# A change to a kernel

A Trainium2 kernel in Tile for eight cores. Each change is traced through the code before it is run; then its result is given, and at the end why.

## The inputs

From the reference program:

~~~python
kernel_name = 'mk_seq_preln_d1_jaxref_r4_b9e82a'
~~~

The reference program's inputs, by name, type and shape, before any split over the cores:

~~~text
L0_attn_qz: bfloat16 [4, 1024, 256]
L0_attn_ternary_factor_u: bfloat16 [1024, 256]
L0_attn_ternary_factor_v: bfloat16 [1024, 256]
L0_ffn_wq: bfloat16 [256, 256]
L0_ffn_wk: bfloat16 [256, 256]
L0_ffn_wv: bfloat16 [256, 256]
L0_ffn_wo: bfloat16 [256, 256]
L0_ffn_w1: bfloat16 [256, 1024]
L0_ffn_w2: bfloat16 [1024, 256]
L0_ffn_w3: bfloat16 [256, 1024]
L0_ffn_attn_norm_w: bfloat16 [256]
L0_ffn_ff_norm_w: bfloat16 [256]
L0_ffn_moe_norm_w: bfloat16 [256]
L0_ffn_router_w: bfloat16 [256, 8]
L0_ffn_ew1: bfloat16 [8, 256, 256]
L0_ffn_ew2: bfloat16 [8, 256, 256]
L0_ffn_ew3: bfloat16 [8, 256, 256]
~~~

## The kernel

This version passes the check below. Parts that the changes do not touch are left out, as marked.

~~~python
import ml_dtypes
import numpy as np
import concourse.bass as bass
from concourse import mybir
from concourse.replica_groups import get_cc_xor_peer_info
BF = mybir.dt.bfloat16
F32 = mybir.dt.float32
ACTF = mybir.ActivationFunctionType
OP = mybir.AluOpType
AX = mybir.AxisListType
EPS = 1e-5
NEG = -30000.0
SAFE = (75.0 / (0.25 * 256.0 * 1.03)) ** 2
def input_shard_spec():
    return {
        "L0_attn_qz": (("core_a", "core_b"), None, None),
        "L0_attn_ternary_factor_u": ("hbm", None),
        "L0_attn_ternary_factor_v": ("hbm", None),
    }
def _tables():
    kc = np.zeros((128, 1024), np.float32)
    qc = np.zeros((2, 128, 512), np.float32)
    for i in range(4):
        kc[32 * i + 16, :] = 1.0
        for j in range(4):
            kc[32 * i + 17 + j, 512 + 128 * j : 512 + 128 * (j + 1)] = 1.0
            qc[0, 32 * i + 17 + j, 128 * j : 128 * (j + 1)] = NEG
    mask = np.where(np.arange(128)[None, :] > np.arange(128)[:, None], NEG, 0.0)
    b16 = ml_dtypes.bfloat16
    return kc, qc.astype(b16), mask.astype(b16)
def kernel(tc, ins, outs):
# ... lines 32 to 43 left out
    with ExitStack() as es:
        sb = es.enter_context(tc.sbuf_pool(name="sb", bufs=1))
        wk = es.enter_context(tc.sbuf_pool(name="wk", bufs=4))
        ps_ctx = tc.psum_pool(name="ps", bufs=1)
        ps = ps_ctx.__enter__()
        def psF():
            return ps.tile([128, 1024], F32, name="F", tag="F", bufs=3)
        def psT():
            return ps.tile([128, 8, 128], BF, name="T", tag="F", bufs=3)
        def psT_f32():
            return ps.tile([128, 512], F32, name="Tf", tag="F", bufs=3)
        def psA():
            return ps.tile([128, 512], F32, name="A", tag="A", bufs=1)
        def psB():
            return ps.tile([128, 512], F32, name="B", tag="B", bufs=1)
        half = nc.sync.partition_id() % 2
        xl = sb.tile([128, 8, 256], BF, name="xl")
        xv = x[0].rearrange("(j two p) d -> two p j d", two=2, p=128)
        uf = sb.tile([128, 4, 256], BF, name="uf")
        vf = sb.tile([128, 4, 256], BF, name="vf")
# ... lines 64 to 68 left out
        recv = sb.tile([128, 8, 256], BF, name="recv")
        gath = sb.tile([128, 7, 4, 256], BF, name="gath")
        ident = sb.tile([128, 128], BF, name="ident")
# ... lines 72 to 74 left out
        mhalf = sb.tile([128, 4], F32, name="mhalf")
        nc.vector.memset(mhalf[:], -0.5)
        def rsqrt(o, i, scale, n):
            nc.gpsimd.tensor_scalar(o, i, scale, EPS, OP.mult, OP.add)
            nc.gpsimd.tensor_tensor(o, o, mhalf[:, 0:n], OP.pow)
        def ln_stats(src, mv):
            st = wk.tile([128, 6], F32, name="bn")
            nc.vector.bn_stats(out=st[:], in_=src)
            nc.vector.bn_aggr(out=mv, in_=st[:])
        fT = {}
        fTt = sb.tile([128, 2, 2, 512], BF, name="fTt", tag="r12")
        for nm, src in (("u", uf), ("v", vf)):
# ... lines 87 to 93 left out
        z = sb.tile([128, 8, 256], BF, name="z", tag="r4")
        mv1 = sb.tile([128, 8, 2], F32, name="mv1")
        rs1 = sb.tile([128, 8], F32, name="rs1")
        nm1 = sb.tile([128, 8], F32, name="nm1")
        zT = sb.tile([128, 2, 1024], BF, name="zT", tag="r5")
# ... lines 99 to 118 left out
        def late(ins_):
            tc.add_manual_dep(ins_.ins, xd.ins.name,
                              mybir.DependencyInfo(mybir.DependencyClass.Sync, mybir.DependencyReason.DATA),
                              reason="weights after the tokens")
        def wload(name, k, n, t=None):
            if t is None:
                t = sb.tile([128, k, n], BF, name="w_" + name)
            late(nc.sync.dma_start(out=t[:, :, :], in_=ins["L0_ffn_" + name].rearrange("(k p) n -> p k n", p=128)))
            return t
        wqk = sb.tile([128, 2, 2, 256], BF, name="wqk", tag="r14")
# ... lines 129 to 132 left out
        kc = sb.tile([128, 512], BF, name="kc")
        late(nc.sync.dma_start(out=kc[:], in_=kc_d[:]))
        kb = sb.tile([128, 1], F32, name="kb")
        late(nc.sync.dma_start(out=kb[:], in_=kb_d[:]))
        qc = sb.tile([128, 512], BF, name="qc")
        late(nc.sync.dma_start(out=qc[:], in_=qc_d[bass.ds(half, 1)].rearrange("o p q -> (o p) q")))
        cmask = sb.tile([128, 128], BF, name="cmask")
        late(nc.sync.dma_start(out=cmask[:], in_=mk_d[:]))
        bones = sb.tile([128, 128], F32, name="bones")
        late(nc.sync.dma_start(out=bones[:], in_=bo_d[:]))
        identf = sb.tile([128, 128], F32, name="identf")
        late(nc.sync.dma_start(out=identf[:], in_=id_d[:]))
        ew = {}
        for nm in ("ew1", "ew3", "ew2"):
            t = sb.tile([128, 8, 2, 256], BF, name=nm)
            late(nc.sync.dma_start(out=t[:], in_=ins["L0_ffn_" + nm].rearrange("e (k p) n -> p e k n", p=128)))
            ew[nm] = t
        wop = sb.tile([128, 4, 256], BF, name="wop")
# ... lines 151 to 155 left out
        for nm in ("attn_norm_w", "ff_norm_w", "moe_norm_w"):
            t = sb.tile([128, 256], BF, name=nm)
            late(nc.sync.dma_start(out=t[:], in_=ins["L0_ffn_" + nm][:].partition_broadcast(128)))
            nw[nm] = t
        wqp = sb.tile([128, 2, 16, 32], BF, name="wqp")
        wkp = sb.tile([128, 2, 16, 32], BF, name="wkp")
# ... lines 162 to 166 left out
        def evict(o, i):
            cnt[0] += 1
            if cnt[0] % 2:
                nc.vector.tensor_copy(o, i)
            else:
                nc.scalar.copy(out=o, in_=i)
        UT = sb.tile([128, 4, 1024], BF, name="UT", tag="r1")
        VT = sb.tile([128, 4, 1024], BF, name="VT", tag="r2")
        Ut = sb.tile([128, 4, 8, 128], BF, name="Ut", tag="r3")
        Vt = sb.tile([128, 4, 8, 128], BF, name="Vt", tag="r9")
        def proj(dst, nm, hp, eng):
            F = psF()
            for n in range(2):
                for k in range(2):
                    nc.tensor.matmul(F[:, n * 512 : (n + 1) * 512], lhsT=fT[nm][:, k, hp * 128 : (hp + 1) * 128],
                                     rhs=zT[:, k, n * 512 : (n + 1) * 512], start=(k == 0), stop=(k == 1))
            if eng == "a":
                nc.scalar.copy(out=dst[:, hp, :], in_=F[:])
            else:
                nc.vector.tensor_copy(dst[:, hp, :], F[:])
        def projN(dst, nm, hp):
            F = psF()
            for t in range(8):
                for k in range(2):
                    nc.tensor.matmul(F[:, t * 128 : (t + 1) * 128], lhsT=zT[:, k, t * 128 : (t + 1) * 128],
                                     rhs=fT[nm][:, k, hp * 128 : (hp + 1) * 128], start=(k == 0), stop=(k == 1))
            nc.vector.tensor_copy(dst[:, hp, :, :].rearrange("p t r -> p (t r)"), F[:])
        v1T = sb.tile([128, 4, 1024], BF, name="v1T", tag="r7")
        v2T = sb.tile([128, 4, 1024], BF, name="v2T", tag="r8")
        part1 = sb.tile([128, 1024], F32, name="part1", tag="r6")
        pairs = []
        for hp in range(4):
            for ti, th in enumerate((1, 0)):
                order = (0, 2, 4, 6) if ti == 0 else (4, 6, 0, 2)
                for pos, st in enumerate(order):
                    pairs.append((hp, th, st, ti, pos))
        live, sgT, acc = {}, {}, {}
        def do_F(p, j):
            hp, th, st, ti, pos = pairs[p]
            F = psF()
# ... lines 207 to 211 left out
            if j == 0:
                live[p] = wk.tile([128, 2, 2, 512], BF, name="sg", tag="sg", bufs=4)
            sg = live[p]
            nc.scalar.activation(sg[:, j, :, :].rearrange("p a t -> p (a t)"), F[:], ACTF.Sigmoid, scale=1.0 / 1024.0)
            if j == 1:
                t = wk.tile([128, 2, 2, 4, 128], BF, name="sgT", tag="sgT", bufs=3)
# ... lines 218 to 220 left out
        def do_v2(p):
            hp, th, st, ti, pos = pairs[p]
            if pos == 0:
                acc["v2"] = psA()
            A = acc["v2"]
            for j in range(2):
                for a in range(2):
                    nc.tensor.matmul(A[a * 64 : (a + 1) * 64, :], lhsT=Ut[:, hp, st + j, a * 64 : a * 64 + 64],
                                     rhs=live[p][:, j, a, :], start=(pos == 0 and j == 0), stop=(pos == 3 and j == 1))
            if pos == 3:
                nc.vector.tensor_copy(v2T[:, hp, th * 512 : (th + 1) * 512], A[:])
        def do_v1(p):
# ... lines 233 to 235 left out
            B = acc["v1"]
# ... lines 237 to 248 left out
        Gs = sb.tile([128, 8, 256], BF, name="Gs", tag="r10")
        xg = sb.tile([128, 8, 256], F32, name="xg", tag="r11")
        xr = xg
        x2 = sb.tile([128, 8, 256], F32, name="x2", tag="r1")
        def do_G(t0):
            G = ps.tile([128, 2, 256], F32, name="G", tag="F", bufs=3)
            for i in range(2):
                n = 0
                for src, fac in ((v1T, uf), (v2T, vf)):
                    for hp in range(4):
                        nc.tensor.matmul(G[:, i, :], lhsT=src[:, hp, (t0 + i) * 128 : (t0 + i + 1) * 128],
                                         rhs=fac[:, hp, :], start=(n == 0), stop=(n == 7))
                        n += 1
            sl = slice(t0, t0 + 2)
            nc.scalar.activation(Gs[:, sl, :], G[:], ACTF.Copy, scale=1.0 / 1024.0)
            dst, addend = (x2, xr) if t0 < 4 else (xg, xl)
            nc.vector.scalar_tensor_tensor(out=dst[:, sl, :], in0=G[:], scalar=1.0 / 1024.0, in1=addend[:, sl, :],
                                           op0=OP.mult, op1=OP.add)
        def send(src_q):
            for arm in tc.SwitchCoreId([mybir.EngineType.Pool]):
                pr = get_cc_xor_peer_info(arm.logical, 1, node_id_4=arm.node_id_4)
                cc.remote_dma(recv[:, 4 * (1 - src_q) : 4 * (1 - src_q) + 4, :], Gs[:, 4 * src_q : 4 * src_q + 4, :],
                              remote_sem=cc.sems[src_q], pid=pr.peer_pid, routing_id=pr.peer_routing_id,
                              dma_engine_mask=pr.peer_dma_mask)
        flag = sb.tile([128, 1], mybir.dt.int32, name="flag")
        gsum = sb.tile([128, 4], F32, name="gsum")
        def bound():
            for g in range(4):
                gq = psT_f32()
                for w, wt in enumerate((wqp, wkp)):
                    for k in range(2):
                        wg = wt[:, k, 4 * g : 4 * g + 4, :].rearrange("p h d -> p (h d)")
                        nc.tensor.matmul(gq[:, w * 128 : (w + 1) * 128], lhsT=wg, rhs=wg, start=(k == 0), stop=(k == 1))
                gm = wk.tile([128, 128], F32, name="gm", tag="gm", bufs=1)
                nc.vector.tensor_tensor(gm[:], gq[:, 0:128], bones[:], OP.mult)
                nc.vector.tensor_tensor(gm[:], gm[:], gq[:, 128:256], OP.mult)
                nc.vector.tensor_reduce(gsum[:, g : g + 1], gm[:], AX.X, OP.add)
            gq = psT_f32()
            nc.tensor.matmul(gq[:, 0:4], lhsT=bones[:], rhs=gsum[:], start=True, stop=True)
            gmx = sb.tile([128, 1], F32, name="gmx")
            nc.vector.tensor_reduce(gmx[:], gq[:, 0:4], AX.X, OP.max)
            gq = psT_f32()
            nc.tensor.matmul(gq[0:1, 0:128], lhsT=gmx[:], rhs=identf[:], start=True, stop=True)
            nc.vector.tensor_reduce(gmx[0:1, :], gq[0:1, 0:128], AX.X, OP.max)
            nc.vector.tensor_scalar(gmx[0:1, :], gmx[0:1, :], SAFE, None, OP.is_le)
            nc.vector.tensor_scalar(flag[0:1, :], gmx[0:1, :], -1.0, 1.0, OP.mult, OP.add)
        LAG = 3
        NP = len(pairs)
        extra = {}
        for hp in range(1, 4):
            b0 = 8 * (hp - 1)
            extra[b0 + 2] = lambda hp=hp: proj(UT, "u", hp, "v")
            extra[b0 + 3] = lambda hp=hp: proj(VT, "v", hp, "v")
            extra[b0 + 5] = lambda hp=hp: projN(Ut, "u", hp)
            extra[b0 + 6] = lambda hp=hp: projN(Vt, "v", hp)
        extra[NP - 6] = bound
        with tc.manual_schedule(engines={mybir.EngineType.PE, mybir.EngineType.SP}):
            proj(UT, "u", 0, "v")
            proj(VT, "v", 0, "a")
            for p in range(NP + LAG):
                if p < NP:
                    do_F(p, 0)
                    do_F(p, 1)
                if p == 0:
                    projN(Ut, "u", 0)
                if p == 1:
                    projN(Vt, "v", 0)
                if p in extra:
                    extra[p]()
                if p == NP - 1:
                    warm = sb.tile([128, 1], BF, name="warm")
# ... lines 320 to 322 left out
                if p >= LAG:
                    do_v1(p - LAG)
                if p == NP:
                    do_G(4)
                if p == NP + 1:
                    do_G(6)
        w1 = wload("w1", 2, 1024)
        w3 = wload("w3", 2, 1024)
        w2 = wload("w2", 8, 256)
        cc = es.enter_context(
            tc.collective(replica_groups=[list(range(8))], shared_outs=[recv[:], gath[:]], sems=4)
        )
        send(1)
        cc.wait_inc(cc.sems[1], 16, acquire=[recv[:, 0:4, :]])
        for i in range(2):
            nc.gpsimd.tensor_tensor(xr[:, 2 * i : 2 * i + 2, :], xl[:, 2 * i : 2 * i + 2, :],
                                    recv[:, 2 * i : 2 * i + 2, :], OP.add)
        with tc.manual_schedule(engines={mybir.EngineType.PE}):
            do_G(0)
            do_G(2)
        send(0)
        cc.wait_inc(cc.sems[0], 16, acquire=[recv[:, 4:8, :]])
        ps_ctx.__exit__(None, None, None)
        ps = es.enter_context(tc.psum_pool(name="ps2", bufs=1, reuse_waits="tile"))
        def psS():
            return ps.tile([128, 512], F32, name="S", tag="S", bufs=6)
        def psT():
            return ps.tile([128, 8, 128], BF, name="T", tag="S", bufs=6)
        def psA():
            return ps.tile([128, 512], F32, name="A", tag="A", bufs=1)
        def psB():
            return ps.tile([128, 512], F32, name="B", tag="B", bufs=1)
        z2 = sb.tile([128, 8, 256], BF, name="z2", tag="r4")
        z2f = sb.tile([128, 4, 256], F32, name="z2f", tag="r6")
        z2l = sb.tile([128, 4, 256], BF, name="z2l", tag="r13")
        mv2 = sb.tile([128, 8, 2], F32, name="mv2")
        rs2 = sb.tile([128, 8], F32, name="rs2")
        z2T = sb.tile([128, 2, 1024], BF, name="z2T", tag="r5")
        z2lT = sb.tile([128, 2, 512], BF, name="z2lT", tag="r14")
        KT = sb.tile([128, 4, 1024], BF, name="KT", tag="r2")
        QT = sb.tile([128, 4, 512], BF, name="QT", tag="r12")
        vp = sb.tile([128, 8, 16, 32], BF, name="vp", tag="r9")
        nc.gpsimd.memset(vp[:], 1.0)
        nm2 = sb.tile([128, 4], F32, name="nm2")
        zs = [0]
        def ln2(t0):
            sl = slice(t0, t0 + 2)
            if t0 >= 4:
                nc.vector.tensor_tensor(x2[:, sl, :], xg[:, sl, :], recv[:, sl, :], OP.add)
            for t in (t0, t0 + 1):
                ln_stats(x2[:, t, :], mv2[:, t, :])
            rsqrt(rs2[:, sl], mv2[:, sl, 1], 1.0, 2)
            if t0 < 4:
                nc.vector.scalar_tensor_tensor(out=nm2[:, sl], in0=mv2[:, sl, 0], scalar=-1.0, in1=rs2[:, sl],
                                               op0=OP.mult, op1=OP.mult)
            tp = psT()
            for i in range(2):
                t = t0 + i
                nc.vector.tensor_scalar(z2[:, t, :], x2[:, t, :], mv2[:, t, 0:1], rs2[:, t : t + 1],
                                        OP.subtract, OP.mult)
                for k in range(2):
                    nc.tensor.transpose(tp[:, 2 * k + i, :], z2[:, t, k * 128 : (k + 1) * 128], ident[:])
            nc.vector.tensor_copy(z2T[:, :, t0 * 128 : (t0 + 2) * 128],
                                  tp[:, 0:4, :].rearrange("p (k i) s -> p k (i s)", k=2))
            if t0 < 4:
                for t in (t0, t0 + 1):
                    nc.scalar.activation(z2f[:, t, :], x2[:, t, :], ACTF.Identity, bias=nm2[:, t : t + 1],
                                         scale=rs2[:, t : t + 1])
                nc.vector.tensor_tensor(z2l[:, sl, :], z2f[:, sl, :], z2[:, sl, :], OP.subtract)
        def qproj():
            for g in range(4):
                F = psS()
                for k in range(2):
                    nc.tensor.matmul(F[:], lhsT=wqp[:, k, 4 * g : 4 * g + 4, :].rearrange("p h d -> p (h d)"),
                                     rhs=z2T[:, k, 0:512], start=(k == 0), stop=(k == 1))
                nc.vector.tensor_tensor(QT[:, g, :], F[:], qc[:], OP.add)
        def kproj(hh):
            for g in range(4):
                F = psS()
                for k in range(2):
                    nc.tensor.matmul(F[:], lhsT=wkp[:, k, 4 * g : 4 * g + 4, :].rearrange("p h d -> p (h d)"),
                                     rhs=z2T[:, k, hh * 512 : (hh + 1) * 512], start=(k == 0), stop=(k == 1))
                if hh == 0:
                    nc.scalar.activation(KT[:, g, 0:512], F[:], ACTF.Identity, bias=kb[:])
                else:
                    nc.vector.tensor_tensor(KT[:, g, 512:1024], F[:], kc[:], OP.add)
        def vproj(t0):
            F = psS()
            for i in range(2):
                for k in range(2):
                    nc.tensor.matmul(F[:, i * 256 : (i + 1) * 256], lhsT=z2T[:, k, (t0 + i) * 128 : (t0 + i + 1) * 128],
                                     rhs=wv[:, k, :], start=(k == 0), stop=(k == 1))
            nc.scalar.copy(out=vp[:, t0 : t0 + 2, :, 0:16], in_=F[:].rearrange("p (i h d) -> p i h d", i=2, d=16))
        def lowT():
            tp = psT()
            for k in range(2):
                for i in range(4):
                    nc.tensor.transpose(tp[:, 4 * k + i, :], z2l[:, i, k * 128 : (k + 1) * 128], ident[:])
            nc.vector.tensor_copy(z2lT[:], tp[:].rearrange("p (k i) s -> p k (i s)", k=2))
        gbc = sb.tile([128, 8, 512], BF, name="gbc", tag="r8")
        gateb = sb.tile([128, 4, 8], BF, name="gateb")
        def router():
            lg = psS()
            for i in range(4):
                n = 0
                for src in (z2T, z2lT):
                    for k in range(2):
                        nc.tensor.matmul(lg[:, i * 8 : (i + 1) * 8], lhsT=src[:, k, i * 128 : (i + 1) * 128], rhs=rw[:, k, :],
                                         start=(n == 0), stop=(n == 3))
                        n += 1
            lgv = lg[:, 0:32].rearrange("p (i e) -> p i e", e=8)
            lmax = sb.tile([128, 4], F32, name="lmax")
            nc.vector.tensor_reduce(lmax[:], lgv, AX.X, OP.max)
            ev = sb.tile([128, 4, 8], F32, name="ev")
            nc.vector.tensor_tensor(ev[:], lgv, lmax[:].unsqueeze(2).to_broadcast([128, 4, 8]), OP.subtract)
            nc.scalar.activation(ev[:], ev[:], ACTF.Exp)
            esum = sb.tile([128, 4], F32, name="esum")
            nc.vector.tensor_reduce(esum[:], ev[:], AX.X, OP.add)
            nc.vector.reciprocal(esum[:], esum[:])
            top = sb.tile([128, 4, 8], F32, name="top")
            rep = sb.tile([128, 4, 8], F32, name="rep")
            for i in range(4):
                nc.vector.max(out=top[:, i, :], in_=ev[:, i, :])
            nc.vector.memset(top[:, :, 2:8], -5.0)
            for i in range(4):
                nc.vector.match_replace(out=rep[:, i, :], in_to_replace=top[:, i, :], in_values=ev[:, i, :], imm_value=0.0)
            gate = sb.tile([128, 4, 8], F32, name="gate")
            nc.vector.tensor_tensor(gate[:], ev[:], rep[:], OP.subtract)
            nc.vector.tensor_tensor(gateb[:], gate[:], esum[:].unsqueeze(2).to_broadcast([128, 4, 8]), OP.mult)
        def gates():
            for e in range(8):
                gp = psS()
                for i in range(4):
                    nc.tensor.matmul(gp[:, i * 128 : (i + 1) * 128], lhsT=gateb[:, i, e : e + 1].to_broadcast([128, 128]),
                                     rhs=ident[:], start=True, stop=True)
                nc.scalar.activation(gbc[:, e, :], gp[:], ACTF.Copy, scale=0.5)
        def row_maxima():
            mx = wk.tile([128, 4, 2, 16], F32, name="mx", tag="mx", bufs=1)
            mpad = wk.tile([128, 16, 32], BF, name="mpad", tag="mpad", bufs=1)
            nc.vector.memset(mpad[:], 0.0)
            for j in range(4):
                n = (j + 1) * 128
                for h in range(16):
                    g, i = h // 4, h % 4
                    for w in range(2):
                        F = psS()
                        nc.tensor.matmul(F[:, 0:n], lhsT=QT[32 * i : 32 * i + 32, g, j * 128 : (j + 1) * 128],
                                         rhs=KT[32 * i : 32 * i + 32, g, w * 512 : w * 512 + n],
                                         start=True, stop=(w == 1), tile_position=(32 * i, 0))
                        if w == 0:
                            nc.tensor.matmul(F[:, j * 128 : n], lhsT=ident[:], rhs=cmask[:], start=False, stop=True,
                                             skip_group_check=True)
                        nc.vector.tensor_reduce(mx[:, j, w, h : h + 1], F[:, 0:n], AX.X, OP.max)
                nc.vector.tensor_tensor(mx[:, j, 0, :], mx[:, j, 0, :], mx[:, j, 1, :], OP.max)
                nc.vector.tensor_scalar(mpad[:, :, 16], mx[:, j, 0, :], -1.0, None, OP.mult)
                tp = psT()
                for g in range(4):
                    nc.tensor.transpose(tp[:, g, :], mpad[:, 4 * g : 4 * g + 4, :].rearrange("p h d -> p (h d)"), ident[:])
                nc.vector.tensor_tensor(QT[:, :, j * 128 : (j + 1) * 128], QT[:, :, j * 128 : (j + 1) * 128],
                                        tp[:, 0:4, :], OP.add)
        oT = sb.tile([128, 4, 512], BF, name="oT", tag="r10")
        shuf = [16 + i if i < 16 else i for i in range(32)]
        pvs, Ps = {}, {}
        def att_S(st):
            hf, g, j = st
            q0 = 256 * hf
            lo = max(128 * j, q0)
            n = q0 + 256 - lo
            F = [psS() for _ in range(4)]
            for w in range(2):
                kt = 4 * w + j
                for i in range(4):
                    nc.tensor.matmul(F[i][:, w * 256 : w * 256 + n],
                                     lhsT=KT[32 * i : 32 * i + 32, g, kt * 128 : (kt + 1) * 128],
                                     rhs=QT[32 * i : 32 * i + 32, g, lo : lo + n],
                                     start=True, stop=True, tile_position=(32 * i, 0))
            P = wk.tile([128, 4, 2, 256], BF, name="P", tag="sg", bufs=4)
            for i in range(4):
                nc.scalar.activation(P[:, i, :, 0:n], F[i][:].rearrange("p (w n) -> p w n", w=2)[:, :, 0:n],
                                     ACTF.Exp, scale=0.25)
            if lo == 128 * j:
                nc.gpsimd.affine_select(out=P[:, :, 0, 0:128], in_=P[:, :, 0, 0:128],
                                        pattern=[[0, 4], [1, 128]], compare_op=OP.is_ge, fill=0.0,
                                        base=0, channel_multiplier=-1)
            Ps[st] = P
        def att_PV(st):
            hf, g, j = st
            q0 = 256 * hf
            lo = max(128 * j, q0)
            n = q0 + 256 - lo
            if j == 0:
                pvs[0] = psA()
            pv, P = pvs[0], Ps.pop(st)
            for w in (1, 0):
                kt = 4 * w + j
                for i in range(4):
                    nc.tensor.matmul(pv[32 * i : 32 * i + 32, lo - q0 : 256], lhsT=vp[:, kt, 4 * g + i, :],
                                     rhs=P[:, i, w, 0:n], start=(j == 0 and w == 1), stop=True,
                                     tile_position=(0, 32 * i), skip_group_check=True)
            if j == 2 * hf + 1:
                sm = wk.tile([128, 256], F32, name="sm", tag="sm", bufs=2)
                nc.vector.stream_shuffle(sm[:], pv[:, 0:256], shuf)
                rc = wk.tile([128, 256], F32, name="rc", tag="rc", bufs=2)
                nc.vector.reciprocal(rc[:], sm[:])
                nc.vector.tensor_tensor(oT[:, g, q0 : q0 + 256], pv[:, 0:256], rc[:], OP.mult)
        def rms_scale(src):
            junk = wk.tile([128, 256], BF, name="junk", tag="junk", bufs=2)
            ss = wk.tile([128, 1], F32, name="ss", tag="ss", bufs=4)
            nc.scalar.activation(junk[:], src, ACTF.Square, accum_out=ss[:])
            rs = wk.tile([128, 1], F32, name="rs", tag="rs", bufs=4)
            rsqrt(rs[:], ss[:], 1.0 / 256.0, 1)
            return rs
        def glu(wa, wb, rhs, dst):
            H = [psS(), psS()]
            for w, wt in enumerate((wa, wb)):
                for m in range(2):
                    for k in range(2):
                        nc.tensor.matmul(H[w][:, m * 256 : (m + 1) * 256], lhsT=wt(k, m), rhs=rhs(k),
                                         start=(k == 0), stop=(k == 1))
            th_ = wk.tile([128, 2, 256], BF, name="th_", tag="th_", bufs=2)
            nc.scalar.activation(th_[:].rearrange("p m n -> p (m n)"), H[0][:], ACTF.Tanh, scale=0.5)
            am = wk.tile([128, 2, 256], BF, name="am", tag="am", bufs=2)
            hv = [h[:].rearrange("p (m n) -> p m n", m=2) for h in H]
            nc.vector.scalar_tensor_tensor(out=am[:], in0=th_[:], scalar=1.0, in1=hv[0], op0=OP.add, op1=OP.mult)
            nc.vector.tensor_tensor(dst, am[:], hv[1], OP.mult)
        base = sb.tile([128, 4, 256], F32, name="base", tag="r11")
        hfl = sb.tile([128, 4, 256], F32, name="hfl", tag="r7")
        hb = sb.tile([128, 4, 256], BF, name="hb", tag="r13")
        hT = sb.tile([128, 2, 512], BF, name="hT", tag="r14")
        fg = sb.tile([128, 8, 512], BF, name="fg", tag="r3")
        ob = sb.tile([128, 4, 256], BF, name="ob")
        g2s, mos = {}, {}
        def exp_H(hf, e):
            q0 = 256 * hf
            gg = wk.tile([128, 2, 256], BF, name="gg", tag="gg", bufs=2)
            glu(lambda k, m: ew["ew1"][:, e, k, m * 128 : (m + 1) * 128],
                lambda k, m: ew["ew3"][:, e, k, m * 128 : (m + 1) * 128],
                lambda k: z2T[:, k, q0 : q0 + 256], gg[:])
            g2 = wk.tile([128, 2, 256], BF, name="g2", tag="g2", bufs=3)
            nc.gpsimd.tensor_tensor(g2[:], gg[:], gbc[:, e : e + 1, q0 : q0 + 256].to_broadcast([128, 2, 256]), OP.mult)
            g2s[hf, e] = g2
        def exp_O(hf, e):
            if e == 0:
                mos[0] = psB()
            mo, g2 = mos[0], g2s.pop((hf, e))
            for m in range(2):
                for i in range(2):
                    nc.tensor.matmul(mo[:, i * 256 : (i + 1) * 256], lhsT=g2[:, m, i * 128 : (i + 1) * 128],
                                     rhs=ew["ew2"][:, e, m, :], start=(e == 0 and m == 0 and i == 0),
                                     stop=(e == 7 and m == 1), skip_group_check=True)
            if e == 7:
                ms = wk.tile([128, 2, 256], F32, name="ms", tag="ms", bufs=1)
                nc.vector.tensor_copy(ms[:].rearrange("p i n -> p (i n)"), mo[:])
                for i in range(2):
                    t = 2 * hf + i
                    rs = rms_scale(ms[:, i, :])
                    nc.vector.scalar_tensor_tensor(out=base[:, t, :], in0=ms[:, i, :], scalar=rs[:],
                                                   in1=nw["moe_norm_w"][:], op0=OP.mult, op1=OP.mult)
                    nc.gpsimd.tensor_tensor(base[:, t, :], base[:, t, :], x2[:, t, :], OP.add)
        def dense_a(hf):
            q0 = 256 * hf
            ao = psS()
            for i in range(2):
                t = 2 * hf + i
                for g in range(4):
                    nc.tensor.matmul(ao[:, i * 256 : (i + 1) * 256], lhsT=oT[:, g, t * 128 : (t + 1) * 128],
                                     rhs=wop[:, g, :], start=(g == 0), stop=(g == 3))
                rs = rms_scale(ao[:, i * 256 : (i + 1) * 256])
                tm = wk.tile([128, 256], F32, name="tm", tag="tm", bufs=2)
                nc.vector.scalar_tensor_tensor(out=tm[:], in0=ao[:, i * 256 : (i + 1) * 256], scalar=rs[:],
                                               in1=nw["attn_norm_w"][:], op0=OP.mult, op1=OP.mult)
                nc.vector.tensor_tensor(hb[:, t, :], tm[:], z2f[:, t, :], OP.add)
                nc.gpsimd.tensor_tensor(hfl[:, t, :], tm[:], z2f[:, t, :], OP.add)
                nc.gpsimd.tensor_tensor(base[:, t, :], base[:, t, :], hfl[:, t, :], OP.add)
        def dense_t(hf):
            q0 = 256 * hf
            tp = psT()
            for i in range(2):
                for k in range(2):
                    nc.tensor.transpose(tp[:, 2 * k + i, :], hb[:, 2 * hf + i, k * 128 : (k + 1) * 128], ident[:])
            nc.vector.tensor_copy(hT[:, :, q0 : q0 + 256], tp[:, 0:4, :].rearrange("p (k i) s -> p k (i s)", k=2))
        def dense_h(hf, u):
            q0 = 256 * hf
            glu(lambda k, m: w1[:, k, (2 * u + m) * 128 : (2 * u + m + 1) * 128],
                lambda k, m: w3[:, k, (2 * u + m) * 128 : (2 * u + m + 1) * 128],
                lambda k: hT[:, k, q0 : q0 + 256], fg[:, 2 * u : 2 * u + 2, q0 : q0 + 256])
        def dense_o(hf, i):
            if i == 0:
                mos[1] = psB()
            fo = mos[1]
            t = 2 * hf + i
            for m in range(8):
                nc.tensor.matmul(fo[:, i * 256 : (i + 1) * 256], lhsT=fg[:, m, t * 128 : (t + 1) * 128],
                                 rhs=w2[:, m, :], start=(m == 0), stop=(m == 7))
            rs = wk.tile([128, 1], F32, name="rs", tag="rs", bufs=4)
            junk = wk.tile([128, 256], BF, name="junk", tag="junk", bufs=2)
            ss = wk.tile([128, 1], F32, name="ss", tag="ss", bufs=4)
            nc.scalar.activation(junk[:], fo[:, i * 256 : (i + 1) * 256], ACTF.Square, scale=0.5, accum_out=ss[:])
            rsqrt(rs[:], ss[:], 1.0 / 256.0, 1)
            tm = wk.tile([128, 256], F32, name="tm", tag="tm", bufs=2)
            nc.vector.scalar_tensor_tensor(out=tm[:], in0=fo[:, i * 256 : (i + 1) * 256], scalar=rs[:],
                                           in1=ffh[:], op0=OP.mult, op1=OP.mult)
            nc.vector.tensor_tensor(ob[:, t, :], tm[:], base[:, t, :], OP.add)
        ffh = sb.tile([128, 256], F32, name="ffh")
        nc.gpsimd.tensor_scalar(ffh[:], nw["ff_norm_w"][:], 0.5, None, OP.mult)
        ov = out.rearrange("b (j two p) d -> b two p j d", two=2, p=128)
        def gather(hf):
            sl = slice(2 * hf, 2 * hf + 2)
            total = 0
            for arm in tc.SwitchCoreId([mybir.EngineType.Pool]):
                r = arm.logical % 8
                if r:
                    pr = get_cc_xor_peer_info(arm.logical, r, node_id_4=arm.node_id_4)
                    cc.remote_dma(gath[:, r - 1, sl, :], ob[:, sl, :], remote_sem=cc.sems[2 + hf], pid=pr.peer_pid,
                                  routing_id=pr.peer_routing_id, dma_engine_mask=pr.peer_dma_mask)
                else:
                    n = sum(get_cc_xor_peer_info(arm.logical, q, node_id_4=arm.node_id_4).peer_dma_mask.bit_count()
                            for q in range(1, 8))
                    cc.wait_inc(cc.sems[2 + hf], n, acquire=[gath[:, :, sl, :]])
        ex = [(hf, e) for hf in (1, 0) for e in range(8)]
        done = [0]
        def expert_unit():
            n = done[0]
            done[0] += 1
            if n < 16:
                exp_H(*ex[n])
            if 1 <= n <= 16:
                exp_O(*ex[n - 1])
        pe = {mybir.EngineType.PE}
        with tc.manual_schedule(engines=pe):
            ln2(0)
            ln2(2)
            lowT()
            qproj()
            kproj(0)
# ... lines 658 to 660 left out
            gates()
            for _ in range(3):
                expert_unit()
            ln2(4)
            expert_unit()
            ln2(6)
            expert_unit()
            kproj(1)
            vproj(4)
            vproj(6)
        unsafe = nc.values_load(flag[0:1, 0:1], engines=[mybir.EngineType.PE, mybir.EngineType.DVE],
                                min_val=0, max_val=1)
        with tc.If(unsafe):
            row_maxima()
        steps1 = [(1, g, j) for g in range(4) for j in range(4)]
        steps0 = [(0, g, j) for g in range(4) for j in range(2)]
        with tc.manual_schedule(engines=pe):
            for n, st in enumerate(steps1):
                att_S(st)
                if n % 4 != 3:
                    expert_unit()
# ... lines 682 to 695 left out
            att_S(steps0[7])
            dense_o(1, 0)
            att_PV(steps0[6])
            dense_o(1, 1)
            att_PV(steps0[7])
        gather(1)
        with tc.manual_schedule(engines=pe):
# ... lines 703 to 706 left out
            for i in range(2):
                dense_o(0, i)
        gather(0)
        is0 = nc.sync.partition_id() == 0
        with tc.If(is0):
            for hf in (1, 0):
                sl = slice(2 * hf, 2 * hf + 2)
                nc.sync.dma_start(out=ov[0, 0][:, sl, :], in_=ob[:, sl, :])
                for r in range(1, 8):
                    nc.sync.dma_start(out=ov[r // 2, r % 2][:, sl, :], in_=gath[:, r - 1, sl, :])
~~~

## The check

Each version is built for the chip and then run in the instruction-level simulator with its race detector on. The run must end, and the outputs must be finite and agree with the reference within bounds. A version can fail by a data race, a semaphore race, a deadlock, NaN or inf, wrong values, a read of memory that it has not written, or a refusal by the build. The simulator fills memory that was never written with NaN and refuses most reads of bytes that still belong to an earlier tile. Tile gives a tile its slot at its first write; tiles of one tag take their slots in the order in which the code first writes them, while other ready work may be reordered; a deadlock over slots is found when the kernel is built.

## Change 1, to the kernel above

~~~diff
--- before.py
+++ after.py
@@ -191,6 +191,8 @@
                     nc.tensor.matmul(F[:, t * 128 : (t + 1) * 128], lhsT=zT[:, k, t * 128 : (t + 1) * 128],
                                      rhs=fT[nm][:, k, hp * 128 : (hp + 1) * 128], start=(k == 0), stop=(k == 1))
             nc.vector.tensor_copy(dst[:, hp, :, :].rearrange("p t r -> p (t r)"), F[:])
+        def natT(dst, src, hp):
+            nc.sync.dma_start_transpose(out=dst[:, hp, :, :], in_=src[:, hp, :])
         v1T = sb.tile([128, 4, 1024], BF, name="v1T", tag="r7")
         v2T = sb.tile([128, 4, 1024], BF, name="v2T", tag="r8")
         part1 = sb.tile([128, 1024], F32, name="part1", tag="r6")
@@ -272,26 +274,30 @@
                               dma_engine_mask=pr.peer_dma_mask)
         flag = sb.tile([128, 1], mybir.dt.int32, name="flag")
         gsum = sb.tile([128, 4], F32, name="gsum")
-        def bound():
-            for g in range(4):
+        gmx = sb.tile([128, 1], F32, name="gmx")
+        def bound(st):
+            if st < 2:
+                for g in (2 * st, 2 * st + 1):
+                    gq = psT_f32()
+                    for w, wt in enumerate((wqp, wkp)):
+                        for k in range(2):
+                            wg = wt[:, k, 4 * g : 4 * g + 4, :].rearrange("p h d -> p (h d)")
+                            nc.tensor.matmul(gq[:, w * 128 : (w + 1) * 128], lhsT=wg, rhs=wg, start=(k == 0),
+                                             stop=(k == 1))
+                    gm = wk.tile([128, 128], F32, name="gm", tag="gm", bufs=2)
+                    nc.vector.tensor_tensor(gm[:], gq[:, 0:128], bones[:], OP.mult)
+                    nc.vector.tensor_tensor(gm[:], gm[:], gq[:, 128:256], OP.mult)
+                    nc.vector.tensor_reduce(gsum[:, g : g + 1], gm[:], AX.X, OP.add)
+            elif st == 2:
                 gq = psT_f32()
-                for w, wt in enumerate((wqp, wkp)):
-                    for k in range(2):
-                        wg = wt[:, k, 4 * g : 4 * g + 4, :].rearrange("p h d -> p (h d)")
-                        nc.tensor.matmul(gq[:, w * 128 : (w + 1) * 128], lhsT=wg, rhs=wg, start=(k == 0), stop=(k == 1))
-                gm = wk.tile([128, 128], F32, name="gm", tag="gm", bufs=1)
-                nc.vector.tensor_tensor(gm[:], gq[:, 0:128], bones[:], OP.mult)
-                nc.vector.tensor_tensor(gm[:], gm[:], gq[:, 128:256], OP.mult)
-                nc.vector.tensor_reduce(gsum[:, g : g + 1], gm[:], AX.X, OP.add)
-            gq = psT_f32()
-            nc.tensor.matmul(gq[:, 0:4], lhsT=bones[:], rhs=gsum[:], start=True, stop=True)
-            gmx = sb.tile([128, 1], F32, name="gmx")
-            nc.vector.tensor_reduce(gmx[:], gq[:, 0:4], AX.X, OP.max)
-            gq = psT_f32()
-            nc.tensor.matmul(gq[0:1, 0:128], lhsT=gmx[:], rhs=identf[:], start=True, stop=True)
-            nc.vector.tensor_reduce(gmx[0:1, :], gq[0:1, 0:128], AX.X, OP.max)
-            nc.vector.tensor_scalar(gmx[0:1, :], gmx[0:1, :], SAFE, None, OP.is_le)
-            nc.vector.tensor_scalar(flag[0:1, :], gmx[0:1, :], -1.0, 1.0, OP.mult, OP.add)
+                nc.tensor.matmul(gq[:, 0:4], lhsT=bones[:], rhs=gsum[:], start=True, stop=True)
+                nc.vector.tensor_reduce(gmx[:], gq[:, 0:4], AX.X, OP.max)
+            else:
+                gq = psT_f32()
+                nc.tensor.matmul(gq[0:1, 0:128], lhsT=gmx[:], rhs=identf[:], start=True, stop=True)
+                nc.vector.tensor_reduce(gmx[0:1, :], gq[0:1, 0:128], AX.X, OP.max)
+                nc.vector.tensor_scalar(gmx[0:1, :], gmx[0:1, :], SAFE, None, OP.is_le)
+                nc.vector.tensor_scalar(flag[0:1, :], gmx[0:1, :], -1.0, 1.0, OP.mult, OP.add)
         LAG = 3
         NP = len(pairs)
         extra = {}
@@ -299,9 +305,13 @@
             b0 = 8 * (hp - 1)
             extra[b0 + 2] = lambda hp=hp: proj(UT, "u", hp, "v")
             extra[b0 + 3] = lambda hp=hp: proj(VT, "v", hp, "v")
-            extra[b0 + 5] = lambda hp=hp: projN(Ut, "u", hp)
-            extra[b0 + 6] = lambda hp=hp: projN(Vt, "v", hp)
-        extra[NP - 6] = bound
+            if hp == 2:
+                extra[b0 + 5] = lambda hp=hp: natT(Ut, UT, hp)
+            else:
+                extra[b0 + 5] = lambda hp=hp: projN(Ut, "u", hp)
+            extra[b0 + 6] = lambda hp=hp: natT(Vt, VT, hp)
+        for st, p in enumerate((25, 26, 27, 28)):
+            extra[p] = lambda st=st: bound(st)
         with tc.manual_schedule(engines={mybir.EngineType.PE, mybir.EngineType.SP}):
             proj(UT, "u", 0, "v")
             proj(VT, "v", 0, "a")
@@ -330,12 +340,14 @@
         w3 = wload("w3", 2, 1024)
         w2 = wload("w2", 8, 256)
         cc = es.enter_context(
-            tc.collective(replica_groups=[list(range(8))], shared_outs=[recv[:], gath[:]], sems=4)
+            tc.collective(replica_groups=[list(range(8))], shared_outs=[recv[:], gath[:]], sems=5)
         )
+        unsafe = nc.values_load(flag[0:1, 0:1], engines=[mybir.EngineType.PE, mybir.EngineType.DVE],
+                                min_val=0, max_val=1)
         send(1)
         cc.wait_inc(cc.sems[1], 16, acquire=[recv[:, 0:4, :]])
         for i in range(2):
-            nc.gpsimd.tensor_tensor(xr[:, 2 * i : 2 * i + 2, :], xl[:, 2 * i : 2 * i + 2, :],
+            nc.vector.tensor_tensor(xr[:, 2 * i : 2 * i + 2, :], xl[:, 2 * i : 2 * i + 2, :],
                                     recv[:, 2 * i : 2 * i + 2, :], OP.add)
         with tc.manual_schedule(engines={mybir.EngineType.PE}):
             do_G(0)
@@ -365,16 +377,13 @@
         nc.gpsimd.memset(vp[:], 1.0)
         nm2 = sb.tile([128, 4], F32, name="nm2")
         zs = [0]
-        def ln2(t0):
+        def ln2_stats(t0):
             sl = slice(t0, t0 + 2)
-            if t0 >= 4:
-                nc.vector.tensor_tensor(x2[:, sl, :], xg[:, sl, :], recv[:, sl, :], OP.add)
             for t in (t0, t0 + 1):
                 ln_stats(x2[:, t, :], mv2[:, t, :])
             rsqrt(rs2[:, sl], mv2[:, sl, 1], 1.0, 2)
-            if t0 < 4:
-                nc.vector.scalar_tensor_tensor(out=nm2[:, sl], in0=mv2[:, sl, 0], scalar=-1.0, in1=rs2[:, sl],
-                                               op0=OP.mult, op1=OP.mult)
+        def ln2_z(t0):
+            sl = slice(t0, t0 + 2)
             tp = psT()
             for i in range(2):
                 t = t0 + i
@@ -382,13 +391,22 @@
                                         OP.subtract, OP.mult)
                 for k in range(2):
                     nc.tensor.transpose(tp[:, 2 * k + i, :], z2[:, t, k * 128 : (k + 1) * 128], ident[:])
+            if t0 < 4:
+                nc.vector.scalar_tensor_tensor(out=nm2[:, sl], in0=mv2[:, sl, 0], scalar=-1.0, in1=rs2[:, sl],
+                                               op0=OP.mult, op1=OP.mult)
             nc.vector.tensor_copy(z2T[:, :, t0 * 128 : (t0 + 2) * 128],
                                   tp[:, 0:4, :].rearrange("p (k i) s -> p k (i s)", k=2))
-            if t0 < 4:
-                for t in (t0, t0 + 1):
-                    nc.scalar.activation(z2f[:, t, :], x2[:, t, :], ACTF.Identity, bias=nm2[:, t : t + 1],
-                                         scale=rs2[:, t : t + 1])
-                nc.vector.tensor_tensor(z2l[:, sl, :], z2f[:, sl, :], z2[:, sl, :], OP.subtract)
+        def ln2_low(t0):
+            sl = slice(t0, t0 + 2)
+            for t in (t0, t0 + 1):
+                nc.scalar.activation(z2f[:, t, :], x2[:, t, :], ACTF.Identity, bias=nm2[:, t : t + 1],
+                                     scale=rs2[:, t : t + 1])
+            nc.vector.tensor_tensor(z2l[:, sl, :], z2f[:, sl, :], z2[:, sl, :], OP.subtract)
+        def ln2_peer(t0):
+            sl = slice(t0, t0 + 2)
+            nc.vector.tensor_tensor(x2[:, sl, :], xg[:, sl, :], recv[:, sl, :], OP.add)
+            ln2_stats(t0)
+            ln2_z(t0)
         def qproj():
             for g in range(4):
                 F = psS()
@@ -449,8 +467,8 @@
             gate = sb.tile([128, 4, 8], F32, name="gate")
             nc.vector.tensor_tensor(gate[:], ev[:], rep[:], OP.subtract)
             nc.vector.tensor_tensor(gateb[:], gate[:], esum[:].unsqueeze(2).to_broadcast([128, 4, 8]), OP.mult)
-        def gates():
-            for e in range(8):
+        def gates(es_):
+            for e in es_:
                 gp = psS()
                 for i in range(4):
                     nc.tensor.matmul(gp[:, i * 128 : (i + 1) * 128], lhsT=gateb[:, i, e : e + 1].to_broadcast([128, 128]),
@@ -481,7 +499,6 @@
                 nc.vector.tensor_tensor(QT[:, :, j * 128 : (j + 1) * 128], QT[:, :, j * 128 : (j + 1) * 128],
                                         tp[:, 0:4, :], OP.add)
         oT = sb.tile([128, 4, 512], BF, name="oT", tag="r10")
-        shuf = [16 + i if i < 16 else i for i in range(32)]
         pvs, Ps = {}, {}
         def att_S(st):
             hf, g, j = st
@@ -520,11 +537,13 @@
                                      rhs=P[:, i, w, 0:n], start=(j == 0 and w == 1), stop=True,
                                      tile_position=(0, 32 * i), skip_group_check=True)
             if j == 2 * hf + 1:
-                sm = wk.tile([128, 256], F32, name="sm", tag="sm", bufs=2)
-                nc.vector.stream_shuffle(sm[:], pv[:, 0:256], shuf)
-                rc = wk.tile([128, 256], F32, name="rc", tag="rc", bufs=2)
-                nc.vector.reciprocal(rc[:], sm[:])
-                nc.vector.tensor_tensor(oT[:, g, q0 : q0 + 256], pv[:, 0:256], rc[:], OP.mult)
+                pT = wk.tile([128, 8, 32], F32, name="pT", tag="pT", bufs=2)
+                nc.vector.transpose(pT[:].rearrange("p c r -> p (c r)"), pv[:, 0:256])
+                rc = wk.tile([128, 8], F32, name="rc", tag="rc", bufs=2)
+                nc.vector.reciprocal(rc[:], pT[:, :, 16])
+                oN = wk.tile([128, 8, 32], BF, name="oN", tag="oN", bufs=2)
+                nc.vector.tensor_tensor(oN[:], pT[:], rc[:].unsqueeze(2).to_broadcast([128, 8, 32]), OP.mult)
+                nc.vector.transpose(oT[:, g, q0 : q0 + 256], oN[:].rearrange("p c r -> p (c r)"))
         def rms_scale(src):
             junk = wk.tile([128, 256], BF, name="junk", tag="junk", bufs=2)
             ss = wk.tile([128, 1], F32, name="ss", tag="ss", bufs=4)
@@ -554,7 +573,7 @@
         g2s, mos = {}, {}
         def exp_H(hf, e):
             q0 = 256 * hf
-            gg = wk.tile([128, 2, 256], BF, name="gg", tag="gg", bufs=2)
+            gg = wk.tile([128, 2, 256], BF, name="gg", tag="gg", bufs=3)
             glu(lambda k, m: ew["ew1"][:, e, k, m * 128 : (m + 1) * 128],
                 lambda k, m: ew["ew3"][:, e, k, m * 128 : (m + 1) * 128],
                 lambda k: z2T[:, k, q0 : q0 + 256], gg[:])
@@ -581,15 +600,15 @@
                     nc.gpsimd.tensor_tensor(base[:, t, :], base[:, t, :], x2[:, t, :], OP.add)
         def dense_a(hf):
             q0 = 256 * hf
-            ao = psS()
             for i in range(2):
                 t = 2 * hf + i
+                ao = psS()
                 for g in range(4):
-                    nc.tensor.matmul(ao[:, i * 256 : (i + 1) * 256], lhsT=oT[:, g, t * 128 : (t + 1) * 128],
+                    nc.tensor.matmul(ao[:, 0:256], lhsT=oT[:, g, t * 128 : (t + 1) * 128],
                                      rhs=wop[:, g, :], start=(g == 0), stop=(g == 3))
-                rs = rms_scale(ao[:, i * 256 : (i + 1) * 256])
+                rs = rms_scale(ao[:, 0:256])
                 tm = wk.tile([128, 256], F32, name="tm", tag="tm", bufs=2)
-                nc.vector.scalar_tensor_tensor(out=tm[:], in0=ao[:, i * 256 : (i + 1) * 256], scalar=rs[:],
+                nc.vector.scalar_tensor_tensor(out=tm[:], in0=ao[:, 0:256], scalar=rs[:],
                                                in1=nw["attn_norm_w"][:], op0=OP.mult, op1=OP.mult)
                 nc.vector.tensor_tensor(hb[:, t, :], tm[:], z2f[:, t, :], OP.add)
                 nc.gpsimd.tensor_tensor(hfl[:, t, :], tm[:], z2f[:, t, :], OP.add)
@@ -607,69 +626,75 @@
                 lambda k, m: w3[:, k, (2 * u + m) * 128 : (2 * u + m + 1) * 128],
                 lambda k: hT[:, k, q0 : q0 + 256], fg[:, 2 * u : 2 * u + 2, q0 : q0 + 256])
         def dense_o(hf, i):
-            if i == 0:
-                mos[1] = psB()
-            fo = mos[1]
+            fo = psS()
             t = 2 * hf + i
             for m in range(8):
-                nc.tensor.matmul(fo[:, i * 256 : (i + 1) * 256], lhsT=fg[:, m, t * 128 : (t + 1) * 128],
+                nc.tensor.matmul(fo[:, 0:256], lhsT=fg[:, m, t * 128 : (t + 1) * 128],
                                  rhs=w2[:, m, :], start=(m == 0), stop=(m == 7))
             rs = wk.tile([128, 1], F32, name="rs", tag="rs", bufs=4)
             junk = wk.tile([128, 256], BF, name="junk", tag="junk", bufs=2)
             ss = wk.tile([128, 1], F32, name="ss", tag="ss", bufs=4)
-            nc.scalar.activation(junk[:], fo[:, i * 256 : (i + 1) * 256], ACTF.Square, scale=0.5, accum_out=ss[:])
+            nc.scalar.activation(junk[:], fo[:, 0:256], ACTF.Square, scale=0.5, accum_out=ss[:])
             rsqrt(rs[:], ss[:], 1.0 / 256.0, 1)
             tm = wk.tile([128, 256], F32, name="tm", tag="tm", bufs=2)
-            nc.vector.scalar_tensor_tensor(out=tm[:], in0=fo[:, i * 256 : (i + 1) * 256], scalar=rs[:],
+            nc.vector.scalar_tensor_tensor(out=tm[:], in0=fo[:, 0:256], scalar=rs[:],
                                            in1=ffh[:], op0=OP.mult, op1=OP.mult)
             nc.vector.tensor_tensor(ob[:, t, :], tm[:], base[:, t, :], OP.add)
         ffh = sb.tile([128, 256], F32, name="ffh")
         nc.gpsimd.tensor_scalar(ffh[:], nw["ff_norm_w"][:], 0.5, None, OP.mult)
         ov = out.rearrange("b (j two p) d -> b two p j d", two=2, p=128)
-        def gather(hf):
-            sl = slice(2 * hf, 2 * hf + 2)
-            total = 0
+        def gather(hf, a, b, q):
+            sl = slice(2 * hf + a, 2 * hf + b)
+            sem = cc.sems[2 + q]
             for arm in tc.SwitchCoreId([mybir.EngineType.Pool]):
                 r = arm.logical % 8
                 if r:
                     pr = get_cc_xor_peer_info(arm.logical, r, node_id_4=arm.node_id_4)
-                    cc.remote_dma(gath[:, r - 1, sl, :], ob[:, sl, :], remote_sem=cc.sems[2 + hf], pid=pr.peer_pid,
+                    cc.remote_dma(gath[:, r - 1, sl, :], ob[:, sl, :], remote_sem=sem, pid=pr.peer_pid,
                                   routing_id=pr.peer_routing_id, dma_engine_mask=pr.peer_dma_mask)
                 else:
                     n = sum(get_cc_xor_peer_info(arm.logical, q, node_id_4=arm.node_id_4).peer_dma_mask.bit_count()
                             for q in range(1, 8))
-                    cc.wait_inc(cc.sems[2 + hf], n, acquire=[gath[:, :, sl, :]])
+                    cc.wait_inc(sem, n, acquire=[gath[:, :, sl, :]])
         ex = [(hf, e) for hf in (1, 0) for e in range(8)]
         done = [0]
         def expert_unit():
             n = done[0]
             done[0] += 1
+            if 2 <= n <= 17:
+                exp_O(*ex[n - 2])
             if n < 16:
                 exp_H(*ex[n])
-            if 1 <= n <= 16:
-                exp_O(*ex[n - 1])
         pe = {mybir.EngineType.PE}
+        with tc.manual_schedule(engines={mybir.EngineType.PE, mybir.EngineType.DVE}):
+            ln2_stats(0)
+            ln2_stats(2)
+            ln2_z(0)
+            ln2_z(2)
+            ln2_low(0)
+            qproj()
+            ln2_low(2)
         with tc.manual_schedule(engines=pe):
-            ln2(0)
-            ln2(2)
+            kproj(0)
+            exp_H(1, 0)
             lowT()
-            qproj()
-            kproj(0)
             router()
             vproj(0)
             vproj(2)
-            gates()
-            for _ in range(3):
-                expert_unit()
-            ln2(4)
+            exp_H(1, 1)
+            done[0] = 2
+            gates(range(0, 4))
             expert_unit()
-            ln2(6)
+            gates(range(4, 8))
+            expert_unit()
+            ln2_peer(4)
+            expert_unit()
+            ln2_peer(6)
             expert_unit()
             kproj(1)
             vproj(4)
             vproj(6)
-        unsafe = nc.values_load(flag[0:1, 0:1], engines=[mybir.EngineType.PE, mybir.EngineType.DVE],
-                                min_val=0, max_val=1)
+            expert_unit()
         with tc.If(unsafe):
             row_maxima()
         steps1 = [(1, g, j) for g in range(4) for j in range(4)]
@@ -677,8 +702,9 @@
         with tc.manual_schedule(engines=pe):
             for n, st in enumerate(steps1):
                 att_S(st)
-                if n % 4 != 3:
-                    expert_unit()
+                if n % 4 != 3 or n == 3:
+                    if done[0] < 18:
+                        expert_unit()
                 if n:
                     att_PV(steps1[n - 1])
             att_S(steps0[0])
@@ -698,19 +724,20 @@
             att_PV(steps0[6])
             dense_o(1, 1)
             att_PV(steps0[7])
-        gather(1)
+        gather(1, 0, 2, 0)
         with tc.manual_schedule(engines=pe):
             dense_a(0)
             dense_t(0)
             for u in range(4):
                 dense_h(0, u)
-            for i in range(2):
-                dense_o(0, i)
-        gather(0)
+            dense_o(0, 0)
+        gather(0, 0, 1, 1)
+        with tc.manual_schedule(engines=pe):
+            dense_o(0, 1)
+        gather(0, 1, 2, 2)
         is0 = nc.sync.partition_id() == 0
         with tc.If(is0):
-            for hf in (1, 0):
-                sl = slice(2 * hf, 2 * hf + 2)
+            for sl in (slice(2, 4), slice(0, 1), slice(1, 2)):
                 nc.sync.dma_start(out=ov[0, 0][:, sl, :], in_=ob[:, sl, :])
                 for r in range(1, 8):
                     nc.sync.dma_start(out=ov[r // 2, r % 2][:, sl, :], in_=gath[:, r - 1, sl, :])
~~~

### Trace

1. The diff in order.
 - `natT`: a new transposing DMA on the SP queue from `UT`/`VT` (r1, r2) into `Ut`/`Vt` (r3, r9).
 - `bound(st)`: four stages at p = 25..28; `gmx` is hoisted, `gm` has 2 buffers, PSUM tag F.
 - `extra`: `projN` becomes `natT` for `Vt` hp 1..3 and `Ut` hp 2.
 - `sems=5`; `values_load(flag)` moves before `send(1)`; the `xr` add moves from Pool to DVE.
 - `ln2` is split into `ln2_stats`, `ln2_z`, `ln2_low`, `ln2_peer`.
 - `gates(es_)` takes a range over `gbc` (r8).
 - `att_PV`: shuffle becomes two DVE transposes with `pT`, `rc`, `oN`.
 - `exp_H`: `gg` has 3 buffers. `dense_a` and `dense_o` use one `psS` tile per 128 tokens.
 - `gather(hf, a, b, q)`: three gathers on `sems[2..4]`.
 - `expert_unit` has lag 2; the schedule before attention is reordered, with two direct `exp_H` calls; the step loop is capped at `done[0] < 18`.
 - The output loop uses three slices.

2. `natT`. `src[:, hp, :]` is [128, 1024] bf16, rank by token; the destination is [128, 8, 128]. The transpose needs dst[p, hp, t, r] = src[r, t*128+p], which is what `projN` gave. Two-byte elements, an SBUF destination and an HWDGE queue fit the Trainium skill's DMA transpose constraints. For hp = 1, `VT` is projected at p = 3 and transposed at p = 6; the first pair of hp 1 is p = 8, whose `do_v1` runs in trip 11. For hp = 2, `UT` is projected at 10 and transposed at 13, before pair 16. For hp = 3, `VT` is projected at 19 and transposed at 22, before pair 24.

3. Can the SP order close a cycle? SP in trip 6 waits for the `VT` copy on DVE, which waits for matmuls of trip 3. PE needs that `natT` result only in trip 11. The lines of `do_F` that fill `sgT` are left out; nothing printed makes the trip-3 matmuls wait for a trip-6 SP item. Sends start after the loop, and Tile serializes transposes against remote-DMA sends. No cycle is visible.

4. `bound`. Existing `extra` keys go up to 22 (b0 = 16 gives 18, 19, 21, 22), so 25..28 overwrite nothing. Stage 0 fills `gsum` columns 0, 1; stage 1 fills 2, 3; stage 2 reads all four and writes `gmx`; stage 3 reads `gmx` and writes `flag[0:1, :]`. Each `gq` is read out by DVE in its own stage. The write of `flag` at p = 28 precedes the moved `values_load` in code, so the register load has its producer.

5. Semaphores. `sem = cc.sems[2 + q]` is evaluated before the generator expression that reuses the name `q`, whose scope is its own. Indices are 2, 3, 4 out of 5. Slices are 2:4, 0:1, 1:2, each on its own semaphore, with each wait's `n` summed over seven peers. The output loop reads exactly these slices. Each semaphore has a single round, so no wait can be met by another's increments.

6. The `xr` add on DVE has both inputs in SBUF at partition 0 and writes float32; this is legal. The acquire on `recv[:, 0:4, :]` precedes it.

7. Split `ln2`, PE and DVE manual. DVE order: stats of tokens 0..3, `z2[0]`, `z2[1]`, `nm2`, copy of `tp` to `z2T`, the same for 2 and 3, then `z2l` of 0..1, the four `QT` adds, then `z2l` of 2..3. Is anything read before it is written? `ln2_low(0)` reads `nm2[:, 0:2]`, written in `ln2_z(0)`; `qproj` reads `z2T[:, k, 0:512]`, complete after `ln2_z(2)`. The `tp` copy follows both transposes' inputs on DVE, so PE can make progress. This closes.

8. The new order of the next block: `kproj(0)`, `exp_H(1, 0)`, `lowT()`, `router()`, `vproj(0)`, `vproj(2)`, `exp_H(1, 1)`, `done[0] = 2`, `gates(range(0, 4))`. Lines 658 to 660, left out of the listing, appear in the diff as `router()`, `vproj(0)`, `vproj(2)`, so nothing is hidden here. What does `exp_H` read? The hunk on it changes only `bufs=3` of `gg` and ends at the `glu` call. The lines after it are untouched: `nc.gpsimd.tensor_tensor(g2[:], gg[:], gbc[:, e : e + 1, q0 : q0 + 256].to_broadcast([128, 2, 256]), OP.mult)`. So `exp_H(1, 0)` reads `gbc[:, 0, 256:512]` and `exp_H(1, 1)` reads `gbc[:, 1, 256:512]`.

9. Who writes `gbc`? Its only printed writer is in `gates`: `nc.scalar.activation(gbc[:, e, :], gp[:], ACTF.Copy, scale=0.5)`. That is first called after both direct `exp_H` calls. `gbc` is `sb.tile(..., tag="r8")`, and r8 belonged to `v2T`. Could scheduling rescue the order? Tile derives dependencies from the order of the code's accesses: a read placed before the write becomes at most a write-after-read, so the later `gates` write would wait for the read, never the reverse. In addition, `router` comes after `exp_H(1, 0)`, so `gateb` does not exist yet either. At this read `gbc` has no slot of its own, since a slot comes at the first write; the bytes in r8 are those of `v2T`. The passing kernel called `gates()` before its first `expert_unit()`, which put all eight columns in place.

10. Does the rest of that schedule hold? From `done[0] = 2`, unit 2 needs gate column 2, which `gates(range(0, 4))` has written; unit 3 needs column 3. Five units in the block bring `done` to 7. The attention loop offers 13 places, and the cap uses 11, units 7 to 17. Unit 17 does `exp_O(*ex[15])`. With lag 2, at most three `g2` tiles are live at the edge, and `exp_O` comes first in each unit. Only columns 0 and 1 for hf = 1 are read early.

11. `att_PV`. The 32x32 block transpose gives pT[32i+q, c, r] = pv[32i+r, 32c+q]; column r = 16 is a ones column of `vp`, hence the softmax sum. Scaling and transposing back restores `oT`'s layout. Rows 16..31 become 1 as before. Whether the DVE block transpose takes float32 the Trainium skill does not say; this is met after step 9 in any case.

12. `dense_a` and `dense_o` now use columns 0:256 of separate `psS` banks, each with its own start and stop. Lines 682 to 695, partly left out, may hold further calls; they come later and cannot supply `gbc`.

13. Weighing. The read in step 9 is certain in every schedule and lies ahead of attention and the gathers. If it were let through, experts 0 and 1 of the second half would be scaled by stale `v2T` values, a wrong-value result; but a read of a tile with no write, over bytes of an earlier tile, is refused first. The forecast is failure by a read of memory that the kernel has not written under that name.

Verdict before the run: it reads memory that it has not written, or goes out of bounds (chance of passing: 3 in 100).

### Result

The version read memory that it had not written, or went out of bounds.

~~~text
concourse.bass_interp.WorkerFailure: Worker process crashed during simulation: 1 (exit code 1), 2 (exit code 1), 4 (exit code 1), 5 (exit code 1), 6 (exit code 1), 7 (exit code 1), 8 (exit code 1)
Worker 1 raised RuntimeError: Attempt to read data for sbuf tensor gbc_2365 (id: 141) accessed memory that's potentially conflicting with
- v2T_255 (line 197, id: 50)
(The other workers' errors are in this exception's `raised`, and on stderr.)
~~~

## Trying a fix

Steps 8 and 9 found it: `gbc_2365` read over `v2T_255` in r8 is `exp_H(1, 0)` multiplying by `gbc` before `gates`. The `glu` half needs no gate, so only the multiply must move behind `gates(range(0, 4))`, for experts 0 and 1.

~~~diff
--- before.py
+++ after.py
@@ -571,5 +571,5 @@
         fg = sb.tile([128, 8, 512], BF, name="fg", tag="r3")
         ob = sb.tile([128, 4, 256], BF, name="ob")
-        g2s, mos = {}, {}
+        g2s, mos, ggs = {}, {}, {}
         def exp_H(hf, e):
             q0 = 256 * hf
@@ -578,4 +578,8 @@
                 lambda k, m: ew["ew3"][:, e, k, m * 128 : (m + 1) * 128],
                 lambda k: z2T[:, k, q0 : q0 + 256], gg[:])
+            ggs[hf, e] = gg
+        def exp_G(hf, e):
+            q0 = 256 * hf
+            gg = ggs.pop((hf, e))
             g2 = wk.tile([128, 2, 256], BF, name="g2", tag="g2", bufs=3)
             nc.gpsimd.tensor_tensor(g2[:], gg[:], gbc[:, e : e + 1, q0 : q0 + 256].to_broadcast([128, 2, 256]), OP.mult)
@@ -666,4 +670,5 @@
             if n < 16:
                 exp_H(*ex[n])
+                exp_G(*ex[n])
         pe = {mybir.EngineType.PE}
         with tc.manual_schedule(engines={mybir.EngineType.PE, mybir.EngineType.DVE}):
@@ -685,4 +690,6 @@
             done[0] = 2
             gates(range(0, 4))
+            exp_G(1, 0)
+            exp_G(1, 1)
             expert_unit()
             gates(range(4, 8))
~~~

Both early products stay in `gg` until `gates(range(0, 4))` has written columns 0 to 3, so every multiply follows its gate. Two waiting `gg` tiles fit the three buffers, and unit 2 takes the third; `g2` also holds at most three. `exp_O` of expert 0 comes later in PE order. The remaining risk is a second fault, in the attention transposes, the gathers or left-out lines, that the early stop hid. Chance of passing: 80 in 100.

The patched version passed the check.

The run confirms the order as patched; it tests no hunk alone, and the patched version was not run on a chip. This cures the fault: each multiply now follows the `gates` call that writes its column. The early `glu` work stays; only the two early Pool multiplies move later, and they could never have run correctly before their gates. The message names the tile `gbc` but no instruction. Every printed read of `gbc` is the `g2` multiply, and the only ones placed before `gates` were those of `exp_H(1, 0)` and `exp_H(1, 1)`. Which of the two was reported is not shown, and the cause does not turn on it.

## Why change 1 failed

A read placed before the write in the code gets no wait on that write, and the simulator refuses most reads of bytes that still belong to an earlier tile, this one included. The first half is how Tile derives dependencies from the order of accesses; the second is the stated check. Before the change, the call `gates()` ahead of the first `expert_unit()` put all eight columns in place.

A chip would be harmed too (not run): by the code, experts 0 and 1 of half 1 would be scaled by whatever r8 held instead of the gates.

The trace in hindsight. The forecast was right. Step 9 decided it, with step 8 supplying the call order. Recounted: 5 units after `done[0] = 2` give 7; 12 + 1 = 13 places in the loop, of which 11 are used, units 7 to 17. Step 11 left open whether the DVE transpose takes float32; the patched version keeps those lines and passed, which settles it for the build and the simulator, not for a chip. Steps 3 and 12 touched left-out lines in `do_F` and before `dense_o(1, 0)`, and the verdict did not rest on them. No second fault showed: the `natT` order and the semaphores also stand in the patched version.

To carry over. When a change hoists a call to a helper ahead of another stage, list everything the helper's lines read, the lines outside the diff included, and check that the writes of the very parts it reads still come earlier in the code. An earlier write to another part of the tile is not enough: `gates(range(0, 4))` writes nothing that expert 4 reads.
